# A change to a kernel

A Trainium2 kernel in raw Bass. Each change is traced through the code before it is run; then its result is given, and at the end why.

## The inputs

From the reference program:

~~~python
kernel_name = 'mk_adj_ffn_d1_adj_r2_f91e2a'
~~~

The reference program's inputs, by name, type and shape:

~~~text
x: float32 [64, 128, 384]
adj: float32 [64, 128, 128]
L0_gnn_Wq: float32 [384, 384]
L0_gnn_Wk: float32 [384, 384]
L0_gnn_Wv: float32 [384, 384]
L0_gnn_bv: float32 [384]
L0_gnn_Wo: float32 [384, 384]
L0_gnn_bo: float32 [384]
L0_ffn_router_w: float32 [4, 384]
L0_ffn_router_b: float32 [4]
L0_ffn_w1: float32 [4, 384, 768]
L0_ffn_b1: float32 [4, 768]
L0_ffn_w2: float32 [4, 768, 384]
L0_ffn_b2: float32 [4, 384]
L0_ffn_ln_g: float32 [384]
L0_ffn_ln_b: float32 [384]
~~~

## The kernel

This version passes the check below. Parts that the changes do not touch are left out, as marked.

~~~python
import math
from contextlib import ExitStack
import concourse.bass as bass
from concourse import mybir
F32 = mybir.dt.float32
F32R = mybir.dt.float32r
I32 = mybir.dt.int32
ALU = mybir.AluOpType
ACT = mybir.ActivationFunctionType
AX = mybir.AxisListType
P = 128
BANK = 512
# ... lines 13 to 18 left out
def reached(engine, semaphore, count):
    if not isinstance(count, int) or count > 0:
        engine.wait_ge(semaphore, count)
def gnn_moe_kernel(nc, x, adj, Wq, Wk, Wv, bv, Wo, bo, router_w, router_b, w1, b1, w2, b2, ln_g, ln_b, out):
    B, N, D = x.shape
    E, _, F = w1.shape
    HEAD = 32
    HEADS = D // HEAD
    DC = D // P
    FC = F // P
    QUAD = P // HEAD
# ... lines 30 to 33 left out
    HPB = BANK // N
    HALF = F // 2
    FOLDS = 3
    ROUTED = B // 2
    PIECES = E * FC
# ... lines 39 to 42 left out
    w1h_dram = nc.dram_tensor("w1h_scratch", (E, P, DC, F), F32, kind="Internal").ap()
    w2_dram = nc.dram_tensor("w2_scratch", (P, 2, E, FC, D), F32, kind="Internal").ap()
    ut_dram = nc.dram_tensor("ut_scratch", (B, P, DC, N), F32, kind="Internal").ap()
    with ExitStack() as ctx:
        def sb(name, shape, dt=F32, to=ctx):
            return to.enter_context(nc.sbuf_tensor(name, shape, dt))
# ... lines 49 to 65 left out
        w1_lo = sb("w1_lo", [P, E, DC, F], F32R)
# ... lines 67 to 71 left out
        for m in range(2):
            wt_hi.append(sb(f"wt_hi{m}", [P, DC, D], F32R, s1))
            wt_lo.append(sb(f"wt_lo{m}", [P, DC, D], F32R, s1))
# ... lines 75 to 84 left out
        wt_hi.append(sb("wt_hi2", [P, DC, D], F32R, s1))
        wt_lo.append(sb("wt_lo2", [P, DC, D], F32R, s1))
        xt_hi.append(sb("xt_hi1", [P, DC, 2 * N], F32R, s1))
        xt_lo.append(sb("xt_lo1", [P, DC, 2 * N], F32R, s1))
        adj_in = [sb(f"adj_in{p}", [P, 2, N], F32, s1) for p in range(2)]
        q_t.append(sb("q_t1", [P, DC, 2 * N], F32, s1))
        k_t.append(sb("k_t1", [P, DC, 2 * N], F32, s1))
# ... lines 92 to 95 left out
        for g in range(2):
            att.append(sb(f"att{g}", [P, HEADS, N], F32, s1))
            if g == 1:
                fold = sb("fold", [P, HEADS, N // 2], F32, s1)
            prob.append(sb(f"prob{g}", [P, HEADS, N], F32, s1))
# ... lines 101 to 104 left out
        def attended(g):
            ot.append(sb(f"ot{g}", [P, DC, N], F32, s1))
            ot_hi.append(sb(f"ot_hi{g}", [P, DC, N], F32R, s1))
            ot_lo.append(sb(f"ot_lo{g}", [P, DC, N], F32R, s1))
        attended(0)
        wt_hi.append(sb("wt_hi3", [P, DC, D], F32R, s1))
        wt_lo.append(sb("wt_lo3", [P, DC, D], F32R, s1))
        xu = [sb(f"xu{p}", [P, 2, 2, D], F32, s1) for p in range(2)]
        ut_out = [sb(f"ut_out{g}", [P, DC, N], F32, s1) for g in range(2)]
        attended(1)
        ones = sb("ones", [P, P], F32, s1)
        weighed = sb("weighed", [P, DC, E, ROUTED], F32, s1)
        sb("gap", [P, 640], F32, s1)
        rw_t = sb("rw_t", [P, DC, E], F32, s1)
        rb_wide = sb("rb_wide", [P, E], F32, s1)
        e_wide = sb("e_wide", [P, E], F32, s1)
        e_less = sb("e_less", [P, E], F32, s1)
        logit = sb("logit", [P, ROUTED, E], F32, s1)
        hit = sb("hit", [P, ROUTED, E], F32, s1)
        top = sb("top", [P, K, ROUTED], F32, s1)
        top_e = sb("top_e", [P, K, ROUTED], F32, s1)
        g_tmp = sb("g_tmp", [P, 2, ROUTED], F32, s1)
        factor = sb("factor", [P, 2, K, ROUTED], F32, s1)
# ... lines 128 to 136 left out
        s1.close()
        w1_hi = sb("w1_hi", [P, E, DC, F], F32R)
        b1_wide = sb("b1_wide", [P, E, 2, HALF])
        ut_in = [sb(f"ut_in{m}", [P, 2, DC, N], F32R) for m in range(2)]
        hid = [sb(f"hid{k}", [P, 2, HALF]) for k in range(K)]
        w2_both = sb("w2_both", [P, 2, E, FC, D], F32R)
        inverse = sb("inverse", [P, 2, HALF])
        at_hi = sb("at_hi", [P, FC, N], F32R)
        at_lo = sb("at_lo", [P, FC, N], F32R)
        half_t = sb("half_t", [P, 2, HALF])
        miss2 = sb("miss2", [P, 2, HALF])
        xz = [sb(f"xz{m}", [P, 2, D]) for m in range(2)]
        b2_wide = sb("b2_wide", [P, E, D])
        xz.append(sb("xz2", [P, 2, D]))
        lng_wide = sb("lng_wide", [P, D])
        lnb_wide = sb("lnb_wide", [P, D])
        xz.append(sb("xz3", [P, 2, D]))
        under = {}
        edge = 0
        for name, tiles in (("unused", (unused,)), ("qk0", (q_t[0], k_t[0])), ("wv", (wt_hi[2], wt_lo[2])), ("xt1", (xt_hi[1], xt_lo[1])), ("adj", adj_in),
                            ("qk1", (q_t[1], k_t[1])), ("att0", (att[0],)), ("prob0", (prob[0],)), ("att1", (att[1],)), ("fold", (fold,)),
                            ("prob1", (prob[1],)), ("pt", pt), ("inv_t", (inv_t,)), ("inv_sum", inv_sum), ("ot0", (ot[0], ot_hi[0], ot_lo[0]))):
            width = sum(math.prod(tile[:].shape[1:]) for tile in tiles)
            under[name] = (edge, edge + width)
            edge += width
        assert edge == 2 * E * FC * D
        bank = [ps(f"bank{i}", [P, BANK]) for i in range(8)]
# ... lines 164 to 171 left out
        ut_stored = [sem(f"ut_stored{g}") for g in range(2)]
# ... lines 173 to 180 left out
        pt_mm, pt_act, pt_vec = sem("pt_mm"), sem("pt_act"), sem("pt_vec")
        in_mm, inv_taken = sem("in_mm"), sem("inv_taken")
        o_mm, ot_done, ot_hi_done, ot_lo_done = sem("o_mm"), sem("ot_done"), sem("ot_hi_done"), sem("ot_lo_done")
        wo_mm, xbo_done, x1_done = sem("wo_mm"), sem("xbo_done"), sem("x1_done")
        st2_done, mv2_ready = sem("st2_done"), sem("mv2_ready")
        rs2_eps, rs2_root, rs2_ready, u_done = sem("rs2_eps"), sem("rs2_root"), sem("rs2_ready"), sem("u_done")
        ut_mm, ut_taken, pooled_done = sem("ut_mm"), sem("ut_taken"), sem("pooled_done")
        ut_rounded, ut_split = sem("ut_rounded"), sem("ut_split")
        weighed_done, logit_mm, logits_taken, route_step, gap_done, tanh_gap, routed = sem("weighed_done"), sem("logit_mm"), sem("logits_taken"), sem("route_step"), sem("gap_done"), sem("tanh_gap"), sem("routed")
        w1_loaded, w1h_loaded, w2_loaded = [sem(f"w1_loaded{e}") for e in range(E)], sem("w1h_loaded"), sem("w2_loaded")
# ... lines 191 to 194 left out
        b1_loaded, b2_loaded, ln_loaded = sem("b1_loaded"), sem("b2_loaded"), sem("ln_loaded")
# ... lines 196 to 210 left out
        def has(n):
            return 0 <= n < B
# ... lines 213 to 229 left out
        def reached_before(engine, semaphore, count):
            reached(engine, semaphore, count)
            if not isinstance(count, int):
                engine.sem_inc(passed, 1)
        def piece(h):
            return h - FIRST if 0 <= h - FIRST < 2 * PIECES else None
        def piece_tiles(j):
            if j < PIECES:
                e, c, s = j // FC, j % FC // 2, j % 2
                return w1_lo[:, e, c, s * HALF:(s + 1) * HALF], stage_hi[j % 3][:]
            return stage_lo[j % 3][:], stage_hi[j % 3][:]
        def graph(b, ahead):
            return not isinstance(b, int) or 0 <= b + ahead < B
# ... lines 243 to 253 stand in the diff
            def load_x(t):
                sp.dma_start(x_in[t % 2][:], x[2 * t:2 * t + 2].rearrange("g n d -> n g d")).then_inc(x_loaded[t % 2], 16)
            def load_residual(t):
                sp.dma_start(xu[t % 2][:, :, 0, :], x[2 * t:2 * t + 2].rearrange("g n d -> n g d")).then_inc(xu_loaded[t % 2], 16)
            def load_adj(t):
                sp.dma_start(adj_in[t % 2][:], adj[2 * t:2 * t + 2].rearrange("g n d -> n g d")).then_inc(adj_loaded[t % 2], 16)
            def load_projection(m):
# ... lines 261 to 267 left out
            sp.dma_start(bv_wide[:], bv.rearrange("(o d) -> o d", o=1).partition_broadcast(P)).then_inc(bv_loaded, 16)
# ... lines 269 to 272 left out
            sp.dma_start(bo_wide[:], bo.rearrange("(o d) -> o d", o=1).partition_broadcast(P)).then_inc(small_loaded, 16)
            sp.dma_start(rb_wide[:], router_b.rearrange("(o d) -> o d", o=1).partition_broadcast(P)).then_inc(small_loaded, 16)
# ... lines 275 to 284 left out
                if j < PIECES:
                    e, c, s = j // FC, j % FC // 2, j % 2
                    sp.dma_start(w1h_dram[e, :, c, s * HALF:(s + 1) * HALF], stage_hi[j % 3][:].bitcast(F32)).then_inc(hi_stored[j % 3], 16)
                else:
                    e, c = (j - PIECES) // FC, (j - PIECES) % FC
                    sp.dma_start(w2_dram[:, 1, e, c], stage_hi[j % 3][:].bitcast(F32)).then_inc(hi_stored[j % 3], 16)
                    sp.dma_start(w2_dram[:, 0, e, c], stage_lo[j % 3][:].bitcast(F32)).then_inc(lo_stored[j % 3], 16)
# ... lines 292 to 297 stand in the diff
                    reached(sp, xn_done, 2 * (t + 2) + 2)
                    load_x(t + 4)
                if h % 2 == 1 and 2 <= t < PAIRS:
                    for g in range(2):
                        sp.wait_ge(xu_stored[t % 2][g], 16 * (t // 2))
                    load_residual(t)
                if piece(h - 1) is not None:
# ... lines 305 to 307 left out
                if 1 <= h <= E:
                    load_w1(h - 1)
                if h == B - 3:
                    sp.wait_ge(xt_mm, B)
                    sp.wait_ge(ut_stored[0], 16)
                    load_ut(0, 0)
                if h == B - 1:
                    sp.wait_ge(o_mm, B - 2)
                    sp.wait_ge(ut_stored[1], 16)
                    load_ut(1, 1)
                n = h - 3
# ... lines 319 to 333 stand in the diff
                source = xu_dram[b] if isinstance(b, int) else xu_dram[bass.ds(b, 1)].rearrange("o n s d -> (o n) s d")
                sp.dma_start(xz[m][:], source).then_inc(xz_loaded[m], 16)
# ... lines 336 to 341 stand in the diff
                    load_ut(b + 2, m)
            def send(b, m):
                reached(sp, out_ready, b + 1)
                sp.dma_start(one(out, b), xz[m][:, 1, :]).then_inc(out_stored[m], 16)
            def refill(b, m, lap):
                reached(sp, out_stored[m], 16 * lap)
                load_xz(b, m)
            def load_rest():
                sp.wait_ge(logit_mm, 2)
                load_xz(2, 2)
                sp.dma_start(lng_wide[:], ln_g.rearrange("(o d) -> o d", o=1).partition_broadcast(P)).then_inc(ln_loaded, 16)
                sp.dma_start(lnb_wide[:], ln_b.rearrange("(o d) -> o d", o=1).partition_broadcast(P)).then_inc(ln_loaded, 16)
            def expert_step(b, m, lap):
                finish(b, m)
                if isinstance(b, int) and b == 0:
# ... lines 357 to 362 stand in the diff
                if graph(b, -3) and graph(b, 1):
                    refill(b + 1, (m + 1) % 4, lap + (m + 1) // 4)
            expert_steps(sp, lambda b, m, lap: expert_step(b, m, lap) if graph(b, 0) else send(b - 2, (m - 2) % 4))
            for m in range(4):
                sp.wait_ge(out_stored[m], 16 * (B // 4))
        @block.tensor
        def _(pe):
            def split_product(acc, lhs, rhs, start=True, stop=True):
                terms = [(a, b, c) for c in range(len(lhs)) for a, b in ((0, 0), (0, 1), (1, 0))]
                for n, (a, b, c) in enumerate(terms):
                    last = nc.tensor.matmul(acc, lhs[c][a], rhs[c][b], start=start and n == 0,
                                            stop=stop and n == len(terms) - 1)
                return last
            def transpose_weights(m):
                pe.wait_ge(w_loaded[m], 16)
                for dc in range(DC):
# ... lines 379 to 381 left out
                    for oc in range(DC):
                        last = nc.tensor.transpose(bank[n % 4][:, oc * P:(oc + 1) * P],
                                                   w_raw[m][:, oc, dc * P:(dc + 1) * P], ident[:])
                    last.then_inc(wt_mm, 1)
            def scores(n):
# ... lines 387 to 390 left out
                reached(pe, pt_vec, n - 1)
                reached(pe, pooled_done, n - 3)
                for c in range(DC):
                    for r in range(QUAD):
                        rows = slice(HEAD * r, HEAD * (r + 1))
                        last = nc.tensor.matmul(bank[r][:, c * N:(c + 1) * N], q_t[p][rows, c, cols], k_t[p][rows, c, cols],
                                                start=True, stop=True)
                last.then_inc(s_mm, 1)
            def project_qk(h):
# ... lines 400 to 404 left out
                reached(pe, ot_done, h - 1)
                reached(pe, inv_taken, h - 1)
                for oc in range(DC):
                    acc = bank[4 + oc // 2][:, (oc % 2) * 2 * N:(oc % 2 + 1) * 2 * N]
                    last = split_product(acc, [(wt_hi[m][:, c, oc * P:(oc + 1) * P], wt_lo[m][:, c, oc * P:(oc + 1) * P]) for c in range(DC)],
                                         [(xt_hi[t % 2][:, c, :], xt_lo[t % 2][:, c, :]) for c in range(DC)])
                    if oc > 0:
                        last.then_inc(qk_mm, 1)
            def project_v(n):
# ... lines 414 to 416 left out
                if n == B - 8:
                    pe.wait_ge(logits_taken, 1)
                reached(pe, xt_lo_done, n + 1)
                reached(pe, v_done, n)
                split_product(bank[7][:, 0:D], [(xt_hi[p][:, c, cols], xt_lo[p][:, c, cols]) for c in range(DC)],
                              [(wt_hi[2][:, c, :], wt_lo[2][:, c, :]) for c in range(DC)]).then_inc(v_mm, 1)
            def project_o(n):
# ... lines 424 to 426 left out
                split_product(bank[6][:, 0:D], [(ot_hi[g][:, c, :], ot_lo[g][:, c, :]) for c in range(DC)],
                              [(wt_hi[3][:, c, :], wt_lo[3][:, c, :]) for c in range(DC)]).then_inc(wo_mm, 1)
            def transpose_probs(n, c):
# ... lines 430 to 433 left out
                else:
                    reached(pe, pt_vec, n)
                for i in range(HPB):
                    last = nc.tensor.transpose(bank[c][:, i * N:(i + 1) * N], prob[n % 2][:, c * HPB + i, :], ident[:])
                last.then_inc(pt_mm, 1)
            def spread_inverse(n):
                reached(pe, inv_done, n + 1)
                reached(pe, qk_done, qk_count(n + 1))
                reached(pe, inv_taken, n)
                for c in range(DC):
                    last = nc.tensor.transpose(bank[5][:, c * N:(c + 1) * N], inv_sum[n % 2][:, QUAD * c:QUAD * (c + 1)].rearrange("p h d -> p (h d)"), ident[:])
                last.then_inc(in_mm, 1)
            def attend(n):
                p, g = slot(n), n % 2
                reached(pe, pt_act, 2 * n + 2)
                reached(pe, pt_vec, n + 1)
                reached(pe, v_done, n + 1)
                reached(pe, qk_done, qk_count(n + 1))
                reached(pe, ot_done, n)
                for c in range(DC):
                    for r in range(QUAD):
                        hh, head = r * DC + c, QUAD * c + r
                        last = nc.tensor.matmul(bank[4][HEAD * r:HEAD * (r + 1), c * N:(c + 1) * N], v_sb[p][g][:, head * HEAD:(head + 1) * HEAD],
                                                pt[hh // HPB][:, (hh % HPB) * N:(hh % HPB + 1) * N], start=True, stop=True)
                last.then_inc(o_mm, 1)
            def transpose_u(n):
                reached(pe, u_done, n + 1)
                reached(pe, max_done, QUAD * min(n + 4, B))
                reached(pe, pooled_done, n)
                for c in range(DC):
                    last = nc.tensor.transpose(bank[3][:, c * N:(c + 1) * N], xu[slot(n)][:, n % 2, 1, c * P:(c + 1) * P], ident[:])
                last.then_inc(ut_mm, 1)
            def transpose_x(n):
                reached(pe, xn_done, n + 1)
                reached(pe, xt_lo_done, n)
                reached(pe, x1_done, n - 6)
                for c in range(DC):
                    last = nc.tensor.transpose(bank[6][:, c * N:(c + 1) * N], xn[n % 2][:, c * P:(c + 1) * P], ident[:])
                last.then_inc(xt_mm, 1)
            def logits(half):
                pe.wait_ge(weighed_done, (half + 1) * DC)
# ... lines 475 to 481 stand in the diff
                i = b * K + k
                cell = expert[0:1].rearrange("p b k -> p (b k)")
                cell = cell[:, i:i + 1] if isinstance(i, int) else cell[:, bass.ds(i, 1)]
                return pe.value_load(cell, min_val=0, max_val=E - 1)
            def first_layer(b, k, m, lap, e):
                i = b * K + k
                reached(pe, ut_split, b + 1)
                for s in range(2):
# ... lines 490 to 497 stand in the diff
                last.then_inc(h_mm, 1)
            pe.wait_ge(ident_ready, 2)
            transpose_weights(0)
            for h in STEPS:
                if h == 0:
                    pe.wait_ge(wt_lo_done, 4 * DC)
                if has(h):
# ... lines 505 to 507 left out
                if h == B + 1:
                    pe.wait_ge(routed, 1)
                    pe.wait_ge(w1h_loaded, 16 * E)
                    pe.wait_ge(piece_lo, PIECES)
                    pe.wait_ge(pt_act, 2 * B)
                    first_layer(0, 0, 0, 0, choice(0, 0))
                if h == B + 2:
                    first_layer(0, 1, 0, 0, choice(0, 1))
                if has(h - 2) and h != B:
                    project_o(h - 2)
                if has(h - 1):
                    transpose_probs(h - 1, 0)
                    transpose_probs(h - 1, 1)
# ... lines 521 to 527 stand in the diff
                if has(h - 1):
                    spread_inverse(h - 1)
                if has(h + 2):
                    project_v(h + 2)
                if h == B - 11:
# ... lines 533 to 538 stand in the diff
                    transpose_weights(1)
                    transpose_weights(2)
                if h == -2:
                    transpose_weights(3)
            def transpose_act(b, k):
                i = b * K + k
                _, _, banks = act_tiles(b, k)
                if last_job(b, k):
                    pe.wait_ge(hid_done, 2 * i)
                else:
                    reached(pe, at_lo_done, 2 * i)
                for c in range(FC):
# ... lines 551 to 557 stand in the diff
            def second_layer(b, k, m, e):
                i = b * K + k
                hi, lo, _ = act_tiles(b, k)
# ... lines 561 to 567 stand in the diff
                    last = split_product(y_ps[m % 2][:, 0:D], [(hi[:, c, :], lo[:, c, :]) for c in chunks],
                                         [tuple(w.rearrange("p e c d -> p (e c d)")[:, bass.ds(e * (FC * D) + c * D, D)]
                                                for w in (w2_both[:, 1], w2_both[:, 0])) for c in chunks],
                                         start=k == 0 and s == 0, stop=k == K - 1 and s == 1)
                last.then_inc(y_mm, 1)
            def expert_step(b, m, lap):
                for k in range(K):
                    ahead = isinstance(b, int) and b == 0
                    first_e = choice(b, k) if graph(b, 0) and not ahead else None
                    if graph(b, -1):
                        second_e = choice(b - 1, k)
                        if not last_job(b - 1, k):
                            transpose_act(b - 1, k)
                        if last_job(b - 1, k + 1):
                            transpose_act(b - 1, k + 1)
# ... lines 583 to 593 stand in the diff
            def round_weights(m):
                for n in range(m * DC, (m + 1) * DC):
                    act.wait_ge(wt_mm, n + 1)
                    nc.scalar.activation(wt_hi[m][:, n % DC, :], bank[n % 4][:, 0:D], ACT.Copy).then_inc(wt_hi_done, 1)
            def round_o(n):
                g = n % 2
                reached(act, ot_done, n + 1)
                reached(act, wo_mm, n - 1)
                reached(act, ot_lo_done, n - 1)
                nc.scalar.activation(flat(ot_hi[g][:]), flat(ot[g][:]), ACT.Copy).then_inc(ot_hi_done, 1)
            def round_x(n):
                p, cols = slot(n), slice((n % 2) * N, (n % 2 + 1) * N)
                reached(act, xt_mm, n + 1)
                nc.scalar.activation(xt_hi[p][:, :, cols], bank[6][:, 0:D].rearrange("p (c n) -> p c n", c=DC), ACT.Copy).then_inc(xt_hi_done, 1)
# ... lines 608 to 623 left out
            def take_qk(h):
# ... lines 625 to 627 left out
                nc.scalar.activation(to[:, 0:2, :], bank[4][:].rearrange("p (c n) -> p c n", c=2), ACT.Copy, scale=scale).then_inc(qk_done, 1)
                reached(act, qk_mm, 2 * (h + 2) + 2)
                nc.scalar.activation(to[:, 2, :], bank[5][:, 0:2 * N], ACT.Copy, scale=scale).then_inc(qk_done, 1)
            def take_probs(n, c):
                reached(act, pt_mm, PTC * n + c + 1)
                nc.scalar.activation(pt[c][:], bank[c][:], ACT.Copy).then_inc(pt_act, 1)
            def take_u(n):
                g = n % 2
                reached(act, ut_mm, n + 1)
                reached(act, ut_stored[g], 16 * (n // 2))
                nc.scalar.activation(flat(ut_out[g][:]), bank[3][:, 0:D], ACT.Copy).then_inc(ut_taken, 1)
            def take_inverse(n):
                reached(act, in_mm, n + 1)
                reached(act, ot_done, n)
                nc.scalar.activation(flat(inv_t[:]), bank[5][:, 0:D], ACT.Copy).then_inc(inv_taken, 1)
# ... lines 643 to 657 left out
            def load_w2(first, last):
                cols = slice(under[first][0], under[last][1])
                act.dma_start(w2_both[:].rearrange("p h e c d -> p (h e c d)")[:, cols].bitcast(F32),
                              w2_dram.rearrange("p h e c d -> p (h e c d)")[:, cols]).then_inc(w2_loaded, 16)
            def load_under_projections(h):
# ... lines 663 to 669 left out
                if h == B - 4:
# ... lines 671 to 674 left out
                    act.dma_start(b1_wide[:].rearrange("p e s f -> p (e s f)"), b1.rearrange("(o e) f -> o (e f)", o=1).partition_broadcast(P)).then_inc(b1_loaded, 16)
# ... lines 676 to 697 left out
            def load_under_attended():
                act.wait_ge(ot_done, B)
                act.wait_ge(wo_mm, B - 1)
# ... lines 701 to 704 left out
            def tanh_of_gap(half):
                act.wait_ge(gap_done, half + 1)
                nc.scalar.activation(g_tmp[:, 1, :], g_tmp[:, 0, :], ACT.Tanh, scale=0.5).then_inc(tanh_gap, 1)
            def choice(b, k):
                i = b * K + k
                cell = expert[0:1].rearrange("p b k -> p (b k)")
                cell = cell[:, i:i + 1] if isinstance(i, int) else cell[:, bass.ds(i, 1)]
                return act.value_load(cell, min_val=0, max_val=E - 1)
# ... lines 713 to 736 left out
            for h in STEPS:
# ... lines 738 to 745 left out
                if has(h + 4):
# ... lines 747 to 753 left out
                if has(h):
# ... lines 755 to 757 left out
                if h == B + 2:
                    act.wait_ge(routed, 1)
                    act.wait_ge(wo_mm, B)
# ... lines 761 to 763 left out
                if has(h - 3):
# ... lines 765 to 768 left out
                if has(h - 1):
                    take_probs(h - 1, 0)
                    take_probs(h - 1, 1)
                if h == B - 1:
                    load_under_scores()
                    round_ut(0, 0, 0)
                if h == B:
# ... lines 776 to 785 stand in the diff
                    round_weights(0)
                if h == -3:
                    round_weights(2)
                if h == -2:
                    round_weights(3)
                if has(h) and h != B - 1:
                    exps(h, (2, 3))
# ... lines 793 to 813 left out
            def expert_step(b, m, lap):
                for k in range(K):
                    if isinstance(b, int) and (b, k) == (2, 1):
                        tanh_of_gap(1)
                    if graph(b, 0):
                        e = choice(b, k)
                        if not isinstance(b, int) or (b, k) != (0, 0):
                            activate(b, k, e)
                    if k == 0 and graph(b, -1):
# ... lines 823 to 828 stand in the diff
                        round_ut(b + 1, (m + 1) % 4, lap + (m + 1) // 4)
            expert_steps(act, expert_step)
        @block.gpsimd
        def _(pool):
            nc.gpsimd.memset(ident[:], 0.0).then_inc(ident_ready, 1)
            nc.gpsimd.memset(neg_half[:], -0.5)
            nc.gpsimd.memset(half_col[:], 0.5)
# ... lines 836 to 838 left out
            nc.gpsimd.memset(ones[:], 1.0 / N)
            for e in range(E):
                nc.gpsimd.memset(e_wide[:, e:e + 1], float(e))
                last = nc.gpsimd.memset(e_less[:, e:e + 1], float(e - E))
            last.then_inc(const_ready, 1)
# ... lines 844 to 847 left out
            def rest_of_o(n):
                g = n % 2
                reached(pool, ot_hi_done, n + 1)
                reached(pool, wo_mm, n - 1)
                nc.gpsimd.tensor_tensor(flat(ot_lo[g][:]), flat(ot[g][:]), flat(ot_hi[g][:]).bitcast(F32), ALU.subtract).then_inc(ot_lo_done, 1)
            def root1(n):
# ... lines 854 to 856 left out
                nc.gpsimd.tensor_scalar(rs1[g][:], mv1[g][:, 1:2], EPS, None, ALU.add).then_inc(rs1_eps, 1)
# ... lines 858 to 861 left out
            def root2(n):
# ... lines 863 to 865 left out
                nc.gpsimd.tensor_scalar(rs2[g][:], mv2[g][:, 1:2], EPS, None, ALU.add).then_inc(rs2_eps, 1)
# ... lines 867 to 870 left out
            def fold_scores(n):
# ... lines 872 to 876 left out
                nc.gpsimd.tensor_tensor(fold[:], att[g][:, :, 0:width], att[g][:, :, width:N], ALU.add).then_inc(fold_done, 1)
                for level in range(1, FOLDS):
# ... lines 879 to 881 left out
                    nc.gpsimd.tensor_tensor(to[:, :, 0:width], fold[:, :, 0:width], fold[:, :, width:2 * width], ALU.add).then_inc(fold_done, 1)
            def guard_sums(n):
# ... lines 884 to 888 left out
                nc.gpsimd.tensor_tensor(guarded[:], pad[:], row_sum[n % 2][:], ALU.add).then_inc(guard_done, 1)
            def add_output_bias(n):
                p, g = slot(n), n % 2
                reached(pool, xu_loaded[p], 16 * (pair(n) // 2 + 1))
                nc.gpsimd.tensor_tensor(xu[p][:, g, 0, :], xu[p][:, g, 0, :], bo_wide[:], ALU.add).then_inc(xbo_done, 1)
            for h in STEPS:
                if 0 <= h - 2 < B - 2:
                    rest_of_o(h - 2)
                if has(h - 1):
# ... lines 898 to 900 left out
                if has(h - 2):
                    add_output_bias(h - 2)
                if has(h - 3):
                    root2(h - 3)
                if has(h):
                    fold_scores(h)
                if has(h + 6):
                    root1(h + 6)
            pool.wait_ge(routed, 1)
            def expert_step(b, m, lap):
                if graph(b, -2):
                    reached_before(pool, mv_z_ready, b - 1)
                    nc.gpsimd.tensor_scalar(rs_z[:], mv_z[:, 1:2], EPS, None, ALU.add).then_inc(rs_z_eps, 1)
                    reached(pool, rs_z_eps, b - 1)
                    nc.gpsimd.tensor_tensor(rs_z[:], rs_z[:], neg_half[:], ALU.pow).then_inc(rs_z_ready, 1)
                if graph(b, -1):
                    if isinstance(b, int) and b == 1:
# ... lines 918 to 921 left out
                    x1 = xz[(m - 1) % 4][:, 0, :]
                    nc.gpsimd.tensor_tensor(x1, x1, lnb_wide[:], ALU.add).then_inc(x_based, 1)
            expert_steps(pool, expert_step)
        @block.vector
        def _(dve):
            def rest_of_weights(m):
                for n in range(m * DC, (m + 1) * DC):
                    dve.wait_ge(wt_hi_done, n + 1)
                    nc.vector.tensor_tensor(wt_lo[m][:, n % DC, :], bank[n % 4][:, 0:D],
                                            wt_hi[m][:, n % DC, :].bitcast(F32), ALU.subtract).then_inc(wt_lo_done, 1)
            def add_bias_and_max(n, quadrants):
                p, g = slot(n), n % 2
                for r in quadrants:
# ... lines 935 to 940 left out
                    for c in range(DC):
                        head = QUAD * c + r
                        last = nc.vector.tensor_tensor_reduce(out=att[g][:, head, :], in0=bank[r][:, c * N:(c + 1) * N], in1=adj_in[p][:, g, :],
                                                              scale=-1.0, scalar=HIGHEST, op0=ALU.add, op1=ALU.min,
                                                              accum_out=neg_max[g][:, head:head + 1])
                    last.then_inc(max_done, 1)
            def rest_of_x(n):
                p, cols = slot(n), slice((n % 2) * N, (n % 2 + 1) * N)
                reached(dve, xt_hi_done, n + 1)
                nc.vector.tensor_tensor(xt_lo[p][:, :, cols], bank[6][:, 0:D].rearrange("p (c n) -> p c n", c=DC),
# ... lines 951 to 963 left out
            def residual(n):
                p, g = slot(n), n % 2
                reached(dve, wo_mm, n + 1)
                reached(dve, xbo_done, n + 1)
                nc.vector.tensor_tensor(xu[p][:, g, 0, :], bank[6][:, 0:D], xu[p][:, g, 0, :], ALU.add).then_inc(x1_done, 1)
# ... lines 969 to 973 left out
            def take_probs(n):
                c = PTC - 1
                reached(dve, pt_mm, PTC * n + c + 1)
                nc.vector.tensor_copy(pt[c][:], bank[c][:]).then_inc(pt_vec, 1)
# ... lines 978 to 984 left out
            def sum_nodes(n):
                reached(dve, ut_taken, n + 1)
                nc.vector.tensor_reduce(pooled[:, n, :], bank[3][:, 0:D].rearrange("p (c n) -> p c n", c=DC), AX.X, ALU.add).then_inc(pooled_done, 1)
            def divide(n):
                g = n % 2
                reached(dve, o_mm, n + 1)
                reached(dve, inv_taken, n + 1)
                reached(dve, ot_lo_done, n - 1)
                nc.vector.tensor_tensor(flat(ot[g][:]), bank[4][:, 0:D], flat(inv_t[:]), ALU.mult).then_inc(ot_done, 1)
                if n >= B - 2:
                    dve.wait_ge(ot_done, n + 1)
                    reached(dve, wo_mm, n - 1)
# ... lines 997 to 999 left out
            def take_v(n):
# ... lines 1001 to 1003 left out
                nc.vector.tensor_tensor(v_sb[slot(n)][n % 2][:], bank[7][:, 0:D], bv_wide[:], ALU.add).then_inc(v_done, 1)
# ... lines 1005 to 1017 left out
            def over_experts(v):
                return v.rearrange("p (b o) -> p b o", o=1).to_broadcast([P, ROUTED, E])
            def over_graphs(v):
                return v.rearrange("p (o e) -> p o e", o=1).to_broadcast([P, ROUTED, E])
            def weigh(half):
                graphs = slice(half * ROUTED, (half + 1) * ROUTED)
                dve.wait_ge(pooled_done, (half + 1) * ROUTED)
                dve.wait_ge(small_loaded, 16 * (2 + DC))
                reached(dve, logit_mm, half)
                for c in range(DC):
                    nc.vector.tensor_tensor(weighed[:, c], rw_t[:, c, :].rearrange("p (e o) -> p e o", o=1).to_broadcast([P, E, ROUTED]),
                                            pooled[:, graphs, c].rearrange("p (o b) -> p o b", o=1).to_broadcast([P, E, ROUTED]),
# ... lines 1030 to 1036 stand in the diff
                chained(nc.vector.tensor_reduce(top[:, k, :], logit[:], AX.X, ALU.max))
                chained(nc.vector.tensor_tensor(hit[:], logit[:], over_experts(top[:, k, :]), ALU.is_equal))
                chained(nc.vector.tensor_tensor(hit[:], hit[:], over_graphs(e_less[:]), ALU.mult))
            def route_expert(half, k):
                graphs = slice(half * ROUTED, (half + 1) * ROUTED)
                chained(nc.vector.tensor_reduce(top_e[:, k, :], hit[:], AX.X, ALU.min))
                chained(nc.vector.tensor_scalar(top_e[:, k, :], top_e[:, k, :], float(E), None, ALU.add))
                chained(nc.vector.tensor_copy(expert[:, graphs, k], top_e[:, k, :]))
                if k == 1:
                    nc.vector.tensor_tensor(g_tmp[:, 0, :], top[:, 1, :], top[:, 0, :], ALU.subtract).then_inc(gap_done, 1)
            def route_rest():
                chained(nc.vector.tensor_tensor(hit[:], over_graphs(e_wide[:]), over_experts(top_e[:, 0, :]), ALU.is_equal))
                chained(nc.vector.scalar_tensor_tensor(out=logit[:], in0=hit[:], scalar=LOWEST, in1=logit[:], op0=ALU.mult, op1=ALU.add))
            def route_factors():
                chained(nc.vector.tensor_scalar(factor[:, 0], top_e[:], float(SILU), -0.5, ALU.is_equal, ALU.mult))
                chained(nc.vector.tensor_scalar(factor[:, 1], top_e[:], float(MISH), -3.0, ALU.is_equal, ALU.mult))
                chained(nc.vector.scalar_tensor_tensor(out=factor[:, 0], in0=factor[:, 0], scalar=1.0, in1=factor[:, 1], op0=ALU.add, op1=ALU.add))
            def route_gates(half):
                graphs = slice(half * ROUTED, (half + 1) * ROUTED)
                dve.wait_ge(tanh_gap, half + 1)
                chained(nc.vector.tensor_scalar(gate[:, graphs, 0, 0], g_tmp[:, 1, :], -0.5, 0.5, ALU.mult, ALU.add))
                chained(nc.vector.tensor_scalar(gate[:, graphs, 1, 0], g_tmp[:, 1, :], 0.5, 0.5, ALU.mult, ALU.add))
                nc.vector.tensor_tensor(gate[:, graphs, :, 1], gate[:, graphs, :, 0], factor[:, 0].rearrange("p k b -> p b k"), ALU.mult).then_inc(routed, 1)
            def choice(b, k):
                i = b * K + k
                cell = expert[0:1].rearrange("p b k -> p (b k)")
                cell = cell[:, i:i + 1] if isinstance(i, int) else cell[:, bass.ds(i, 1)]
                return dve.value_load(cell, min_val=0, max_val=E - 1)
            def take_hidden(b, k, m, lap, e):
# ... lines 1066 to 1068 left out
                g = g[:, 2 * i:2 * i + 2] if isinstance(i, int) else g[:, bass.ds(i * 2, 2)]
                reached(dve, h_mm, i + 1)
                for s in range(2):
                    nc.vector.tensor_tensor(hid[k][:, s], hid_ps[k][s][:, 0:HALF],
                                            b1_wide[:].rearrange("p e s f -> p (e s f)")[:, bass.ds(e * F + s * HALF, HALF)],
                                            ALU.add).then_inc(hid_done, 1)
# ... lines 1075 to 1090 left out
            for h in STEPS:
                if h == -4:
                    rest_of_weights(0)
                if has(h):
                    add_bias_and_max(h, (0, 1))
                if has(h + 4):
# ... lines 1097 to 1100 left out
                if has(h):
                    add_bias_and_max(h, (2, 3))
                if has(h - 1):
# ... lines 1104 to 1111 left out
                    take_hidden(0, 1, 0, 0, choice(0, 1))
                if has(h - 2):
                    residual(h - 2)
                if has(h - 1):
                    take_probs(h - 1)
                if h in (B, B + 1):
                    rest_of_ut(h - B, h - B, 0)
                if has(h + 6):
# ... lines 1120 to 1140 stand in the diff
                i = b * K + k
                col = (m * K + k) % 4
                hi, lo, banks = act_tiles(b, k)
                for s in range(2):
                    reached(dve, at_hi_done, 2 * i + s + 1)
                    reached(dve, gate_copied, i + 1)
                    nc.vector.scalar_tensor_tensor(out=flat(lo[:, s * DC:(s + 1) * DC, :]), in0=banks[s][:, 0:HALF],
                                                   scalar=gate_col[:, col, 1:2], in1=flat(hi[:, s * DC:(s + 1) * DC, :]).bitcast(F32),
                                                   op0=ALU.mult, op1=ALU.subtract).then_inc(at_lo_done, 1)
            def add_output_bias(b, k, m, lap, e):
                i = b * K + k
                col = (m * K + k) % 4
                z = xz[m][:, 1, :]
# ... lines 1154 to 1156 left out
                nc.vector.scalar_tensor_tensor(out=z, in0=b2_wide[:].rearrange("p e d -> p (e d)")[:, bass.ds(e * D, D)],
                                               scalar=gate_col[:, col, 0:1], in1=z, op0=ALU.mult, op1=ALU.add).then_inc(bias_done, 1)
            def activate_first(b, k, e):
                i = b * K + k
                with dve.If(e == SILU):
                    for s in range(2):
                        dve.wait_ge(tanh_done, 2 * i + s + 1)
                        nc.vector.scalar_tensor_tensor(out=hid[k][:, s], in0=half_t[:, s], scalar=1.0, in1=hid[k][:, s],
                                                       op0=ALU.add, op1=ALU.mult).then_inc(a_ready[k], 1)
                with dve.Else():
                    dve.nop()
            def activate_second(b, k, e):
                i = b * K + k
                with dve.If(e == MISH):
                    dve.wait_ge(seed_done, i + 1)
                    nc.vector.scalar_tensor_tensor(out=half_t[:], in0=half_t[:], scalar=1.0, in1=inverse[:],
                                                   op0=ALU.add, op1=ALU.mult).then_inc(miss_done, 1)
# ... lines 1174 to 1178 left out
                    nc.vector.scalar_tensor_tensor(out=inverse[:], in0=miss2[:], scalar=1.0, in1=inverse[:],
                                                   op0=ALU.add, op1=ALU.mult).then_inc(inverse_done, 1)
                    dve.wait_ge(inverse_done, i + 1)
                    for s in range(2):
                        nc.vector.scalar_tensor_tensor(out=hid[k][:, s], in0=inverse[:, s], scalar=0.5, in1=hid[k][:, s],
                                                       op0=ALU.add, op1=ALU.mult).then_inc(a_ready[k], 1)
# ... lines 1185 to 1188 left out
            def add_experts(b, m):
                z = xz[m][:, 1, :]
                reached(dve, y_mm, K * (b + 1))
                reached(dve, bias_done, K * (b + 1))
                nc.vector.tensor_tensor(z, y_ps[m % 2][:, 0:D], z, ALU.add).then_inc(z_added, 1)
# ... lines 1194 to 1197 left out
                if isinstance(b, int) and b == 0:
# ... lines 1199 to 1201 left out
            def finish(b, m):
                z = xz[m][:, 1, :]
# ... lines 1204 to 1206 left out
                nc.vector.scalar_tensor_tensor(out=z, in0=z, scalar=rs_z[:], in1=xz[m][:, 0, :], op0=ALU.mult, op1=ALU.add).then_inc(out_ready, 1)
# ... lines 1208 to 1220 left out
            def expert_step(b, m, lap):
                for k in range(K):
                    if graph(b, 0):
                        e = choice(b, k)
                        if not isinstance(b, int) or b > 0:
# ... lines 1226 to 1230 left out
                    if isinstance(b, int):
                        route_second_half(b, k)
                    if k == 1:
                        if isinstance(b, int) and b == 1:
                            dve.wait_ge(b2_loaded, 16)
                        for late in range(K):
                            if isinstance(b, int) and b in (1, 2):
                                add_output_bias(b - 1, late, b - 1, 0, choice(b - 1, late))
                        for late in range(K):
                            if graph(b, 0) and (not isinstance(b, int) or b > 1):
                                add_output_bias(b, late, m, lap, choice(b, late))
                    if graph(b, 0):
                        activate_first(b, k, e)
                    if k == 0 and graph(b, -1):
# ... lines 1245 to 1250 stand in the diff
                        rest_of_ut(b + 1, (m + 1) % 4, lap + (m + 1) // 4)
            expert_steps(dve, expert_step)
_INS = ["x", "adj", "L0_gnn_Wq", "L0_gnn_Wk", "L0_gnn_Wv", "L0_gnn_bv", "L0_gnn_Wo", "L0_gnn_bo", "L0_ffn_router_w",
        "L0_ffn_router_b", "L0_ffn_w1", "L0_ffn_b1", "L0_ffn_w2", "L0_ffn_b2", "L0_ffn_ln_g", "L0_ffn_ln_b"]
def kernel(**inputs):
    import numpy as np
    import concourse.bacc as bacc
    from concourse.bass_utils import run_bass_kernel_spmd
    nc = bacc.Bacc("TRN2", target_bir_lowering=False, num_devices=1)
    arrays, args = {}, []
    for name in _INS:
        a = np.ascontiguousarray(inputs[name])
        arrays[f"in_{name}"] = a
        args.append(nc.dram_tensor(f"in_{name}", a.shape, mybir.dt.from_np(a.dtype), kind="ExternalInput").ap())
# ... lines 1265 to 1268 left out
~~~

## The check

Each version is built for the chip and then run in the instruction-level simulator with its race detector on. The run must end, and the outputs must be finite and agree with the reference within bounds. A version can fail by a data race, a semaphore race, a deadlock, NaN or inf, wrong values, a read of memory that it has not written, or a refusal by the build. The simulator fills memory that was never written with NaN and refuses most reads of bytes that still belong to an earlier tile.

## Change 1, to the kernel above

~~~diff
--- before.py
+++ after.py
@@ -243,11 +243,14 @@
         def flat(v):
             return v.rearrange("p c n -> p (c n)")
         hid_ps, at_ps, y_ps = (bank[0:2], (bank[7], bank[6])), bank[2:4], bank[4:6]
+        logit_ps = [bank[i][:, D:D + E * ROUTED] for i in (7, 5)]
         def last_job(b, k):
             return isinstance(b, int) and (b, k) == (B - 1, K - 1)
         def act_tiles(b, k):
             if last_job(b, k):
                 return tuple(ut_in[i][:].rearrange("p s c n -> p (s c) n") for i in range(2)) + (hid_ps[0],)
+            if isinstance(b, int) and (b, k) == (0, 0):
+                return at_hi, at_lo, (bank[2], bank[5])
             return at_hi, at_lo, at_ps
         @block.sync
         def _(sp):
@@ -292,6 +295,9 @@
             def load_ut(b, m):
                 source = ut_dram[b] if isinstance(b, int) else ut_dram[bass.ds(b, 1)].rearrange("o p c n -> (o p) c n")
                 sp.dma_start(ut_in[m % 2][:, 1].bitcast(F32), source).then_inc(ut_loaded[m % 2], 16)
+            def store_ut(n):
+                reached(sp, ut_taken, n + 1)
+                sp.dma_start(ut_dram[n], ut_out[n % 2][:]).then_inc(ut_stored[n % 2], 16)
             for h in STEPS:
                 t = h // 2
                 if h % 2 == 1 and 2 <= t + 4 < PAIRS:
@@ -319,15 +325,15 @@
                 if has(n):
                     reached(sp, u_done, n + 1)
                     sp.dma_start(xu_dram[n], xu[slot(n)][:, n % 2]).then_inc(xu_stored[slot(n)][n % 2], 16)
-                    reached(sp, ut_taken, n + 1)
-                    sp.dma_start(ut_dram[n], ut_out[n % 2][:]).then_inc(ut_stored[n % 2], 16)
+                    if n < B - 1:
+                        store_ut(n)
                 if h % 2 == 1 and 2 <= t + 2 < PAIRS:
                     reached(sp, max_done, QUAD * (2 * t + 2))
                     load_adj(t + 2)
             for g in range(2):
                 for p in range(2):
                     sp.wait_ge(xu_stored[p][g], 16 * (B // 4))
-                sp.wait_ge(ut_stored[g], 16 * (B // 2))
+                sp.wait_ge(ut_stored[g], 16 * (B // 2 - g))
             def one(tensor, b):
                 return tensor[b] if isinstance(b, int) else tensor[bass.ds(b, 1)].rearrange("o n d -> (o n) d")
             def load_xz(b, m):
@@ -336,6 +342,7 @@
             load_xz(0, 0)
             sp.dma_start(b2_wide[:].rearrange("p e d -> p (e d)"), b2.rearrange("(o e) d -> o (e d)", o=1).partition_broadcast(P)).then_inc(b2_loaded, 16)
             load_xz(1, 1)
+            store_ut(B - 1)
             def finish(b, m):
                 if graph(b, 2):
                     reached(sp, h_mm, K * (b + 1))
@@ -357,6 +364,7 @@
                     load_rest()
                 if isinstance(b, int) and b == 2:
                     sp.wait_ge(routed, 2)
+                    sp.wait_ge(ut_stored[1], 16 * (B // 2))
                     load_xz(3, 3)
                 if graph(b, -2):
                     send(b - 2, (m - 2) % 4)
@@ -475,7 +483,7 @@
                 pe.wait_ge(const_ready, 1)
                 reached(pe, logits_taken, half)
                 for c in range(DC):
-                    last = nc.tensor.matmul(bank[7][:, D:D + E * ROUTED], ones[:], weighed[:, c].rearrange("p e b -> p (e b)"),
+                    last = nc.tensor.matmul(logit_ps[half], ones[:], weighed[:, c].rearrange("p e b -> p (e b)"),
                                             start=c == 0, stop=c == DC - 1)
                 last.then_inc(logit_mm, 1)
             def choice(b, k):
@@ -490,8 +498,6 @@
                     reached(pe, hid_done, 2 * i + s - 3)
                     if isinstance(i, int) and i == 1:
                         pe.wait_ge((v_done, x1_done)[s], B)
-                    if isinstance(i, int) and i == 3 and s == 0:
-                        pe.wait_ge(logits_taken, 2)
                     last = split_product(hid_ps[k][s][:, 0:HALF], [(ut_in[m % 2][:, 0, c, :], ut_in[m % 2][:, 1, c, :]) for c in range(DC)],
                                          [tuple(w[:].rearrange("p e c f -> p (e c f)")[:, bass.ds(e * (DC * F) + (c * F + s * HALF), HALF)]
                                                 for w in (w1_hi, w1_lo)) for c in range(DC)])
@@ -521,7 +527,7 @@
                 if h == B:
                     transpose_probs(B - 1, 2)
                     project_o(B - 2)
-                if has(h - 3):
+                if has(h - 3) and h not in (B, B + 2):
                     transpose_u(h - 3)
                 if has(h - 1) and h != B:
                     transpose_probs(h - 1, 2)
@@ -533,6 +539,8 @@
                     logits(0)
                 if has(h - 1):
                     attend(h - 1)
+                if h == B:
+                    transpose_u(B - 3)
                 if has(h + 5):
                     transpose_x(h + 5)
                 if h == -4:
@@ -551,7 +559,9 @@
                     if c % DC == 0:
                         reached(pe, a_ready[k], 2 * b + c // DC + 1)
                         if isinstance(i, int) and i == 0:
-                            pe.wait_ge((pt_vec, pooled_done)[c // DC], B)
+                            pe.wait_ge((pt_vec, inv_taken)[c // DC], B)
+                        if isinstance(i, int) and i == 1 and c == DC:
+                            pe.wait_ge(pooled_done, B)
                     last = nc.tensor.transpose(banks[c // DC][:, (c % DC) * P:(c % DC + 1) * P],
                                                hid[k][:, c // DC, (c % DC) * P:(c % DC + 1) * P], ident[:])
                 last.then_inc(at_mm, 1)
@@ -561,7 +571,7 @@
                 if k == 0:
                     reached(pe, z_added, b - 1)
                     if isinstance(b, int) and b < 2:
-                        pe.wait_ge((ot_done, inv_taken)[b], B)
+                        pe.wait_ge((ot_done, logits_taken)[b], (B, 2)[b])
                 for s in range(2):
                     reached(pe, at_lo_done, 2 * i + s + 1)
                     chunks = range(s * DC, (s + 1) * DC)
@@ -583,11 +593,13 @@
                     if graph(b, 0) and not ahead:
                         first_layer(b, k, m, lap, first_e)
                     if isinstance(b, int) and (b, k) == (1, 0):
-                        logits(1)
+                        transpose_u(B - 1)
                     if graph(b, -1):
                         if isinstance(b, int) and b == 1 and k == 0:
                             pe.wait_ge(w2_loaded, 16 * 6)
                         second_layer(b - 1, k, m - 1, second_e)
+                    if isinstance(b, int) and (b, k) == (1, 0):
+                        logits(1)
             expert_steps(pe, expert_step)
         @block.scalar
         def _(act):
@@ -776,10 +788,12 @@
                     round_ut(1, 1, 0)
                 if h == B:
                     load_under_probs()
-                if has(h - 3):
+                if has(h - 3) and h not in (B, B + 2):
                     take_u(h - 3)
                 if has(h - 1):
                     take_inverse(h - 1)
+                if h == B:
+                    take_u(B - 3)
                 if has(h + 5):
                     normalise_x(h + 5)
                 if h == -5:
@@ -823,6 +837,8 @@
                         split_act_hi(b - 1, 1, m - 1)
                     if k == 1 and graph(b, 0):
                         split_act_hi(b, 0, m)
+                    if isinstance(b, int) and (b, k) == (0, 1):
+                        take_u(B - 1)
                     if graph(b, 0):
                         invert(b, k, e)
                     if k == 0 and graph(b, 1) and not (isinstance(b, int) and b < 1):
@@ -1030,7 +1046,7 @@
                                             ALU.mult).then_inc(weighed_done, 1)
             def route_logits(half):
                 dve.wait_ge(logit_mm, half + 1)
-                nc.vector.tensor_tensor(logit[:], bank[7][:, D:D + E * ROUTED].rearrange("p (e b) -> p b e", e=E), over_graphs(rb_wide[:]), ALU.add).then_inc(logits_taken, 1)
+                nc.vector.tensor_tensor(logit[:], logit_ps[half].rearrange("p (e b) -> p b e", e=E), over_graphs(rb_wide[:]), ALU.add).then_inc(logits_taken, 1)
             def route_greatest(half, k):
                 if k == 0:
                     dve.wait_ge(logits_taken, half + 1)
@@ -1120,21 +1136,21 @@
                     input_stats(h + 6)
                 if h == -2:
                     rest_of_weights(3)
-                if has(h - 3):
+                if has(h - 3) and h not in (B, B + 2):
                     sum_nodes(h - 3)
                 if piece(h) is not None:
                     rest_of_piece(piece(h))
                 route_first_half(h - (B - 10))
                 if has(h - 1):
                     divide(h - 1)
+                if h == B:
+                    sum_nodes(B - 3)
                 if has(h + 2):
                     take_v(h + 2)
                 if h == B - 12:
                     weigh(0)
                 if h == B - 11:
                     route_logits(0)
-                if h == B + 3:
-                    weigh(1)
                 if has(h):
                     greatest_part(h)
             def split_act_lo(b, k, m):
@@ -1245,6 +1261,9 @@
                         split_act_lo(b - 1, 1, m - 1)
                     if k == 1 and graph(b, 0):
                         split_act_lo(b, 0, m)
+                    if isinstance(b, int) and (b, k) == (0, 1):
+                        sum_nodes(B - 1)
+                        weigh(1)
                     if graph(b, 0):
                         activate_second(b, k, e)
                     if k == 0 and graph(b, 1) and not (isinstance(b, int) and b < 1):
~~~

### Trace

1. Hunks in order.
 - `logit_ps` names bank 7 for half 0 and bank 5 for half 1, columns D onward. `act_tiles(0,0)` now uses banks 2 and 5.
 - SP: `store_ut(n)` is factored out. The loop stores only n < B-1, the wait on `ut_stored[1]` drops to 16*(B//2-1), `store_ut(B-1)` runs after `load_xz(1, 1)`, and a full wait on `ut_stored[1]` precedes `load_xz(3,3)`.
 - PE: `logits` writes `logit_ps[half]`, and `first_layer` loses its `logits_taken` wait. `transpose_u(B-3)` moves after `attend`. `transpose_u(B-1)` moves into expert step (1,0), and `logits(1)` moves after `second_layer(0,0)`. `transpose_act` waits `inv_taken` for job 0 and `pooled_done` for job 1. `second_layer` for b=1 waits `logits_taken` 2.
 - ACT: `take_u(B-3)` moves later in its step; `take_u(B-1)` goes to step (0,1).
 - DVE: `sum_nodes(B-3)` moves, `sum_nodes(B-1)` and `weigh(1)` go to step (0,1), and `route_logits` reads `logit_ps`.

2. Sizes. `take_qk` writes `to[:, 0:2, :]` from a full bank and `to[:, 2, :]` from 2N columns, so 4N=512, N=128 and DC=3, D=384. `hid[k][:, c // DC, ...]` over FC chunks in two halves gives FC=6, HALF=384. HEADS=12, HPB=4. The graph count is a multiple of 4 by `16 * (B // 4)`, so slot(B-1) is pair B/2-1, which is odd, hence slot 1.

3. Bank 3: is it free for the late `transpose_u(B-1)`? Job (0,0) now uses banks 2 and 5 and does not touch bank 3. Job (0,1) uses banks 2 and 3, and its second half has `pe.wait_ge(pooled_done, B)`, which follows `sum_nodes(B-1)`, the last reader. That closes bank 3.

4. Bank 5: job (0,0) writes columns 0:384 after `inv_taken` B, the last reader of the inverse transposes. `logits(1)` writes 384:512 after `second_layer(0,0)`, which waited for `at_lo_done` 2, so both job-0 readers have finished. `second_layer` for b=1 writes bank 5 after `logits_taken` 2. Closed. Bank 7 for `first_layer(0,1)` waits `v_done` B, and half 0 of the logits was taken earlier: `project_v` at B-8 waits `logits_taken` 1. The removed wait only guarded half 1, which no longer uses bank 7.

5. Deadlock? PE in step (1,0) runs transpose_act(0,0), first_layer(1,0), transpose_u(B-1), second_layer(0,0), logits(1). ACT reaches `take_u(B-1)` after split_act_hi(0,0), which needs only the first of these. DVE then runs sum_nodes and weigh(1), which gives `weighed_done` for `logits(1)`. SP blocks in `store_ut(B-1)` until `take_u`; the inputs needed by then (`load_ut` 0 and 1, the w1 pieces) were issued in STEPS. No cycle shows in the printed lines.

6. SBUF lifetimes. `xu` and `ut_out` are in `s1`, which is closed, and later tiles reuse its bytes. Where do they sit? The table `under` ends with ot0 and `assert edge == 2 * E * FC * D`, so w2_both ends exactly where ot_lo0 ends. Take that point as float 0.
 - s1 order after `attended(0)`: wt_hi3 0-1152, wt_lo3 1152-2304, xu0 2304-3840 (2*2*384=1536), xu1 3840-5376, ut_out0 5376-5760, ut_out1 5760-6144, then ot1.
 - Later order after `w2_both`: inverse 0-768, at_hi 768-1536, at_lo 1536-2304, half_t 2304-3072, miss2 3072-3840, xz0 3840-4608, xz1 4608-5376, b2_wide 5376 to 5376+384E.
 The boundaries fall exactly on one another, which supports this layout. The under sum without `unused` is 18176 floats, and E=4 gives 18432, a filler of 256. For any E of at least 2, b2_wide covers both ut_out tiles.

7. Who reads xu1 late? `transpose_u(B-1)` reads `xu[slot(n)][:, n % 2, 1, ...]`, that is xu1[:,1,1,:], floats 4992-5376. These are the bytes of xz1[:, 1, :]. The writer is `load_xz(1, 1)`: `sp.dma_start(xz[m][:], source)`. Is it held until PE has read? Before it SP waits for `xu_stored` (the DMA that reads xu1) and for `ut_stored[1] >= 16*(B//2 - 1)`, which is met by n=B-3. Neither counts PE's transpose of graph B-1. In the old code the full `ut_stored[1]` value implied take_u(B-1), hence ut_mm B, hence the read. That chain is gone.

8. Could another edge order them? The printed SP lines between the reduced wait and `load_xz(1, 1)` are `load_xz(0, 0)` and the b2 load; `load_xz` itself only forms `source` and issues the DMA. On the PE side, `transpose_u` waits on `u_done`, `max_done` and `pooled_done`, none driven by xz_loaded[1]. The only SP wait on `ut_taken` at B, in `store_ut(B - 1)`, is after `load_xz(1, 1)`. The Trainium skill's overview says engines synchronise only through semaphores, so the read and the DMA write are unordered. In time the DMA can be issued well before PE reaches step (1,0), so PE would read graph 1's u for graph B-1.

9. Same question for ut_out1. `take_u(B-1)` writes ut_out[1], floats 5760-6144, which is b2_wide's row for expert 1. The b2 load is issued before `store_ut(B - 1)` and has no wait on that write or on the store that reads it. ACT waits only `ut_mm` and `ut_stored[g]` at 16*((B-1)//2), so nothing orders it against the b2 DMA. A second unordered pair; whichever lands last, either the bias row or the stored transpose is spoiled.

10. The rest is sound: xz0 lies over xu1[:,0], graph B-2, whose transpose is still covered by `ut_stored[0]` at 16*(B//2). The xz2, lng and lnb loads overlying `ones` and `weighed` wait `logit_mm` 2. The added `ut_stored[1]` wait at b=2 comes before the later read of ut_dram for B-1 but after both faulty DMAs. half_t and miss2 lie over xu0, which holds no late reader, as graph B-1 is in slot 1.

11. Forecast: PSUM handling and semaphore counts hold, but moving the last transpose past SP's reduced wait leaves xu1 and ut_out1 live while DMAs overwrite them. Both pairs lack an order on every schedule, so the race detector should report a data race; wrong values would be the follow-on symptom. The residual doubt is allocator placement, which the left-out lines could alter.

Verdict before the run: it fails with a data race (chance of passing: 4 in 100).

### Result

The version failed with a data race.

~~~text
RaceCondition: Single-core race (core 0)
WRITE(b2_wide) without proper synchronization with prior op WRITE(ut_out1) which is Activation instruction #1488, but this WRITE is only synchronized with Activation instructions through #1481. The current op is SDMA packets on HWDGE queue of SP (qSPDynamicHW) engines 0,1,2,3,4,5,6,7,8,9,10,11,12,13,14,15 (#336 on engine 0).
Prior Instruction I-27152 : ACT Activation wait:S[ut_stored1]>=496 out=[dt.float32@ut_out1_set:[[384, 128], [1, 384]]] in=[dt.float32@bank3_set:[[512, 128], [1, 384]], 0, 1, 0] func=ActivationFunctionType.Copy  update:S[ut_taken]++1
Current Instruction I-714 :  SP DMACopy out=[dt.float32@b2_wide_set:[[1536, 128], [1, 1536]]] in=[dt.float32@in_L0_ffn_b2_set:[[0, 128], [1, 1536]]] queue=qSPDynamicHW mode=Copy oob_is_err=True cce_op=AluOpType.bypass single_packet=False ant_dge_precooked=True  update:S[b2_loaded]+=16
~~~

## Trying a fix

Step 9 found it: I-27152 is `take_u(B - 1)` writing `ut_out1`, and I-714 is the `b2_wide` load that SP issues before `store_ut(B - 1)`. Step 7 gives the twin, `load_xz(1, 1)` over `xu1`. `load_xz(1, 1)` needs the last transpose to have read `xu1`, which the last take follows; `b2_wide` needs the last take and also the store to have finished reading.

~~~diff
--- before.py
+++ after.py
@@ -341,7 +341,8 @@
                 sp.dma_start(xz[m][:], source).then_inc(xz_loaded[m], 16)
             load_xz(0, 0)
+            store_ut(B - 1)
+            sp.wait_ge(ut_stored[1], 16 * (B // 2))
             sp.dma_start(b2_wide[:].rearrange("p e d -> p (e d)"), b2.rearrange("(o e) d -> o (e d)", o=1).partition_broadcast(P)).then_inc(b2_loaded, 16)
             load_xz(1, 1)
-            store_ut(B - 1)
             def finish(b, m):
                 if graph(b, 2):
~~~

`store_ut(B - 1)` waits for `ut_taken` B, which follows the transpose's read of `xu1`; the full `ut_stored[1]` count then covers the read of `ut_out1`. SP already blocked on that take before its expert steps, and DVE wants `b2_loaded` only at step (1, 1), so no cycle appears. `xz0` stays early, as graph B-2 is finished. The main risk is a left-out placement or a routing step of DVE that waits for `logit_mm` 2 before `weigh(1)`. Chance of passing: 85 in 100.

The patched version passed the check.

The run confirms that the new order clears the reported pair, and the check found no second fault behind it; no chip ran it. The patch cures the fault. It gives up the early issue of the b2 and `xz1` loads, while `xz0` stays early. `xz1` needed no more than the `ut_taken` wait, so the full `ut_stored[1]` wait before it is more than needed, and the one at `b == 2` is now redundant. No run tested the `xz1` move alone.

## Why change 1 failed

The deciding rule is the one in the Trainium skill's overview: engines synchronise only through semaphores. Before the change, SP's full wait for `ut_stored[1]` stood before all of these loads. It implied the last take, the transpose that the take reads, and the end of the store's read of `ut_out1`.

A chip could be harmed too: `take_u` could overwrite the bias row, or the bias could replace the data to be stored (not run).

The trace in hindsight. Step 9 decided it: it names the b2 load, `ut_out1` and ACT's weak wait, exactly the reported pair. Step 6's layout agrees with the overlap reported; the message gives no addresses.

Step 10 is partly false: "The xz2, lng and lnb loads overlying `ones` and `weighed`". With `b2_wide` at 5376-6912, `lnb_wide` is 8064-8448, wholly inside `gap` (7808-8448); of these three, only `xz2` and the first 128 floats of `lng_wide` meet those tiles.

The second pair, `xz1` over `xu1` (steps 7 and 8), follows from the code but was not reported. The patched version orders it as well. Step 5 rests partly on left-out lines such as `split_act_hi`; the patched version's pass bears out that its order of PE, ACT and DVE work does not deadlock, even with SP waiting for the last store before the two loads.

To carry over. When a store is moved later and a wait count is lowered to match, list every write, by a DMA or by an engine, that the old wait ordered and that can now start before a wait covers the end of the moved store, and check by float ranges whether its destination reuses the bytes that the late producer, its reader or the store still touch.
